# A change to a kernel

A Trainium2 kernel in raw Bass. Each change is traced through the code before it is run; then its result is given, and at the end why.

## The inputs

From the reference program:

~~~python
kernel_name = 'mk_flamingo_gated_d4_seqx_r8_3b4ec9'
~~~

The reference program's inputs, by name, type and shape:

~~~text
x: float32 [4, 512, 128]
ctx_1024: float32 [4, 77, 128]
mask_Bx1xSxS2_ff0: float32 [4, 1, 512, 77]
mask_1x1xSxS2_ik1: int32 [1, 1, 512, 77]
mask_Bx1x1xS2_fk0: float32 [4, 1, 1, 77]
g_xattn: float32 [4]
g_ffn: float32 [4]
L0_xattn_Wq: float32 [128, 128]
L0_xattn_bq: float32 [128]
L0_xattn_Wk: float32 [128, 128]
L0_xattn_bk: float32 [128]
L0_xattn_Wv: float32 [128, 128]
L0_xattn_bv: float32 [128]
L0_xattn_Wo: float32 [128, 128]
L0_xattn_bo: float32 [128]
L0_ffn_w_gate: float32 [352, 128]
L0_ffn_w_up: float32 [352, 128]
L0_ffn_w_down: float32 [128, 352]
L1_xattn_wo_w: float32 [128, 128]
L1_xattn_wo_b: float32 [128]
L1_ffn_router_w: float32 [8, 128]
L1_ffn_router_b: float32 [8]
L1_ffn_w1: float32 [8, 128, 512]
L1_ffn_b1: float32 [8, 512]
L1_ffn_w2: float32 [8, 512, 128]
L1_ffn_b2: float32 [8, 128]
L1_ffn_gamma: float32 [128]
L1_ffn_beta: float32 [128]
L2_xattn_Wq: float32 [8, 8]
L2_xattn_Wk: float32 [8, 8]
L2_xattn_Wv: float32 [8, 8]
L2_xattn_Wo: float32 [128, 128]
L2_xattn_bo: float32 [128]
L2_ffn_weight: float32 [128, 128]
L2_ffn_bias: float32 [128]
L3_xattn_WQ: float32 [128, 128]
L3_xattn_WK: float32 [128, 128]
L3_xattn_WV: float32 [128, 128]
L3_xattn_WO: float32 [128, 128]
L3_ffn_router_w: float32 [16, 128]
L3_ffn_bias: float32 [16]
L3_ffn_gate_w: float32 [16, 128, 128]
L3_ffn_up_w: float32 [16, 128, 128]
L3_ffn_down_w: float32 [16, 128, 128]
L3_ffn_sh_gate_w: float32 [128, 256]
L3_ffn_sh_up_w: float32 [128, 256]
L3_ffn_sh_down_w: float32 [256, 128]
~~~

## The kernel

This version passes the check below. Parts that the changes do not touch are left out, as marked.

~~~python
from contextlib import ExitStack
import numpy as np
import concourse.bass as bass
from concourse import mybir
F32 = mybir.dt.float32
F32R = mybir.dt.float32r
BF16 = mybir.dt.bfloat16
I32 = mybir.dt.int32
ALU = mybir.AluOpType
ACT = mybir.ActivationFunctionType
AX_X = mybir.AxisListType.X
RMAX = bass.bass_isa.ReduceOp.max
B, S, D = 4, 512, 128
K = 77
H, DH = 16, 8
P = 128
TPB = S // P
T = B * TPB
L = 4
N = L * B
G = 4
HG = H // G
GK = HG * K
FI = 352
# ... lines 25 to 32 left out
VC = 18
NV = 4 * G
# ... lines 35 to 61 left out
def program(nc, a, out):
    with ExitStack() as ctx:
        def sb(name, shape, dt=F32):
            return ctx.enter_context(nc.sbuf_tensor(name, shape, dt))
        def sem(name):
            return ctx.enter_context(nc.semaphore(name))
        ps = ctx.enter_context(nc.psum_tensor("ps", [P, 8, 512], F32))
# ... lines 69 to 71 left out
        ident = sb("ident", [P, P])
        identb = sb("identb", [P, P], BF16)
        wp = sb("wp", [P, 11, P])
        cst = sb("cst", [P, 97])
        headsel, groupsel, pick = cst[:, 0:16], cst[:, 16:20], cst[:, 20:21]
        bq, bk, b1 = cst[:, 21:25], cst[:, 25:29], cst[:, 29:33]
        l2rep = cst[:, 33:57].rearrange("p (w e) -> p w e", w=3)
        gates, wr, rbias = cst[:, 57:65], cst[:, 65:81], cst[:, 81:97]
        l2w = sb("l2w", [P, 3, P])
        rows = sb("rows", [P, 8, D])
# ... lines 82 to 101 left out
        nhv = sb("nhv", [P, T])
# ... lines 103 to 133 left out
        with ExitStack() as lent:
            QG = lent.enter_context(nc.sbuf_tensor("QG", [P, 3, G, S], F32R))
# ... lines 136 to 138 left out
        with ExitStack() as lent:
            KG = lent.enter_context(nc.sbuf_tensor("KG", [P, 3, G, GK], F32R))
# ... lines 141 to 148 left out
        VN = sb("VN", [P, 3, NV, VC])
        early = ExitStack()
        def early_sb(name, shape, dt=F32):
            return early.enter_context(nc.sbuf_tensor(name, shape, dt))
        m1s = early_sb("m1s", [P, S])
        rep = early_sb("rep", [P, GK], F32R)
# ... lines 155 to 164 left out
        with ExitStack() as lent:
            qh = lent.enter_context(nc.sbuf_tensor("qh", [P, 2, 2, 2 * FI], F32))
# ... lines 167 to 180 left out
        k_parts = nc.dram_tensor("k_parts", [N, 2, P, GK], F32, kind="Internal").ap()
        c_parts = nc.dram_tensor("c_parts", [B, NE, S], F32, kind="Internal").ap()
        v_parts = nc.dram_tensor("v_parts", [L, P, B, NV * VC], F32, kind="Internal").ap()
        ld_ident, ld_const, ld_ctx, ld_w, ld_w2, ld_ffn, ld_moe, ld_m1 = [sem(n) for n in (
            "ld_ident", "ld_const", "ld_ctx", "ld_w", "ld_w2", "ld_ffn", "ld_moe", "ld_m1")]
        ld_x = [sem(f"ld_x{b}") for b in range(B)]
# ... lines 187 to 193 stand in the diff
        v_biased = sem("v_biased")
        wq_ready, wqT_ps, wqT_ready, tg_ready = [sem(n) for n in (
            "wq_ready", "wqT_ps", "wqT_ready", "tg_ready")]
        km_ready, m1_taken, m3_scaled, m3_rows, moe_split, moe_lo = [sem(n) for n in (
            "km_ready", "m1_taken", "m3_scaled", "m3_rows", "moe_split", "moe_lo")]
        stats_ready, xn_ready, rstd_ready, xT_ps, xT_ready = [sem(n) for n in (
            "stats_ready", "xn_ready", "rstd_ready", "xT_ps", "xT_ready")]
        q_ps, q_hi, q_lo = sem("q_ps"), sem("q_hi"), sem("q_lo")
        qg_in, kg_in, mg_in, vn_in = [[sem(f"{n}{r}") for r in range(3)] for n in ("qg_in", "kg_in", "mg_in", "vn_in")]
        s_ps, max_done, m_split, mT_ps, mT_ready, st_ps, exp_done, pv_done, o_out, oT_ps, att_done, \
            attT_ps, attT_ready, y_ps, y_done = [sem(n) for n in (
                "s_ps", "max_done", "m_split", "mT_ps", "mT_ready", "st_ps", "exp_done", "pv_done", "o_out",
                "oT_ps", "att_done", "attT_ps", "attT_ready", "y_ps", "y_done")]
        xq_done, xqT_ps, xqT_ready, gu_ps, silu_done, h_done, hq_done, hqT_ps, hqT_ready, f0_ps, \
            f0_done = [sem(n) for n in (
                "xq_done", "xqT_ps", "xqT_ready", "gu_ps", "silu_done", "h_done", "hq_done",
                "hqT_ps", "hqT_ready", "f0_ps", "f0_done")]
        h1_ps, h1_ready, f1_ps, f1_read = [sem(n) for n in ("h1_ps", "h1_ready", "f1_ps", "f1_read")]
        am_part, am_all, w8_done, w8T_ps, w8T_ready, x8_done, x8T_ps, x8T_ready, f2_ps, f2_read = [
            sem(n) for n in ("am_part", "am_all", "w8_done", "w8T_ps", "w8T_ready", "x8_done",
                             "x8T_ps", "x8T_ready", "f2_ps", "f2_read")]
        xlo_done, rt_ps, rt_sig, c_done, cT_ps, cT_ready = [sem(n) for n in (
            "xlo_done", "rt_ps", "rt_sig", "c_done", "cT_ps", "cT_ready")]
        g3_ps, u3_ps, s3_done, sc_done, a1_done, h_hi, h_lo, x_final, stored = [sem(n) for n in (
            "g3_ps", "u3_ps", "s3_done", "sc_done", "a1_done", "h_hi", "h_lo", "x_final", "stored")]
        hi3_ready = sem("hi3_ready")
        y3_ready, yT3_ps, dw_hi, dw_lo = sem("y3_ready"), sem("yT3_ps"), sem("dw_hi"), sem("dw_lo")
        c_out = [sem(f"c_out{b}") for b in range(B)]
        cb_in = [sem(f"cb_in{r}") for r in range(CRING)]
        hq_scaled = sem("hq_scaled")
        am_w_part, am_w_all = sem("am_w_part"), sem("am_w_all")
        f3_step, ld_down, ld_ffn1, o_zero = sem("f3_step"), sem("ld_down"), sem("ld_ffn1"), sem("o_zero")
# ... lines 226 to 230 left out
        def wq_of(l): return [wp[:, 0, :], ident[:, :], l2w[:, 0, :], wp[:, 6, :]][l]
        def wk_of(l): return [wp[:, 1, :], ident[:, :], l2w[:, 1, :], wp[:, 7, :]][l]
        def wv_of(l): return [wp[:, 2, :], ident[:, :], l2w[:, 2, :], wp[:, 8, :]][l]
# ... lines 234 to 247 left out
        def _(sp):
            sp.dma_start(ctxT[:, :], a["ctxT"]).then_inc(ld_ctx, 16)
            sp.dma_start(wp[:, 0:3, :], a["wp"][:, 0:3, :]).then_inc(ld_w, 16)
# ... lines 251 to 260 stand in the diff
                sp.wait_ge(km_ready, n + 1)
                sp.dma_start(k_parts[n, 0], kmH[:, n % 2, :].bitcast(F32)).then_inc(k_out[n % 2], 16)
                sp.dma_start(k_parts[n, 1], kmL[:, n % 2, :].bitcast(F32)).then_inc(k_out[n % 2], 16)
            def keys_in(n):
# ... lines 265 to 267 left out
                for part in range(3):
                    sp.dma_start(KG[32 * part:32 * part + 32, n % 3, :, :].bitcast(F32),
                                 k_parts[n, part % 2].rearrange("(g r) k -> r g k", g=G)).then_inc(kg_in[n % 3], 16)
            def values_out(l):
                sp.wait_ge(v_evac, l + 1)
                if l == 0:
                    sp.wait_ge(v_biased, 1)
                sp.wait_ge(v_fill[l], 16)
                for h, k0, k1, j, r0 in RUNS:
                    m, c = PAIRS.index((h // 2, j)), h % 2 * DH
                    sp.dma_start(v_parts[l, r0:r0 + k1 - k0].rearrange("r n (g m c) -> r (n g) m c", g=G, m=4)[:, :, m, c:c + DH],
                                 vs[k0:k1, l * B:(l + 1) * B, :].rearrange("k n (g h d) -> k (n g) h d", h=HG, d=DH)[:, :, h, :]).then_inc(v_out[l], 16)
            def values_in(n):
                if n >= 3:
                    sp.wait_ge(pv_done, NV * (n - 2))
                sp.wait_ge(v_out[n // B], 16 * len(RUNS))
                sp.dma_start(VN[:, n % 3, :, :].rearrange("p c d -> p (c d)"), v_parts[n // B, :, n % B]).then_inc(vn_in[n % 3], 16)
            def queries_in(n):
# ... lines 286 to 292 left out
                for part in range(3):
                    sp.dma_start(QG[32 * part:32 * part + 32, n % 3, :, :].bitcast(F32),
                                 q_parts[n, part // 2].rearrange("(g r) q -> r g q", g=G)).then_inc(qg_in[n % 3], 16)
            def maxima_in(n):
                sp.wait_ge(mT_ready, n + 1)
                for g in range(G):
                    sp.dma_start(QG[98:106, n % 3, g, :].bitcast(F32), mT[32 * g:32 * g + 32, n % 2, :].bitcast(F32)).then_inc(mg_in[n % 3], 16)
            def store(b):
                sp.wait_ge(x_final, b + 1)
# ... lines 302 to 309 stand in the diff
                    sp.dma_start(m1s[:, 0:GK], a["rep"]).then_inc(ld_m1, 16)
                elif i <= B:
# ... lines 312 to 317 stand in the diff
            keys_out(1)
            keys_in(1)
# ... lines 320 to 330 stand in the diff
            sp.dma_start(w2s[:, :, :], a["w2"].rearrange("(c p) d -> p c d", p=P)).then_inc(ld_ffn1, 16)
            sp.dma_start(w8[:, :], a["w8"]).then_inc(ld_ffn1, 16)
            for l in range(L):
                if l == 2:
                    sp.wait_ge(f1_ps, B)
                    sp.dma_start(mst[:, :, :], a["moe_gate"]).then_inc(ld_moe, 16)
                    sp.dma_start(low[:, :, :], a["low"].partition_broadcast(P)).then_inc(ld_moe, 16)
                for k in range(-2, B):
                    if k + 2 < B and l * B + k + 2 >= 2:
                        queries_in(l * B + k + 2)
                    if l == 0 and k in (-1, 1, 3):
# ... lines 342 to 348 stand in the diff
                        sp.dma_start(mst[:, :, :], a["moe_up"]).then_inc(ld_moe, 16)
                    if k >= 0 and l * B + k + 3 < N:
                        keys_out(l * B + k + 3)
                        keys_in(l * B + k + 3)
                    if k == 0 and l + 1 < L:
                        sp.dma_start(v_parts[l + 1], a["vn"].unsqueeze(1).to_broadcast([P, B, NV * VC])).then_inc(v_fill[l + 1], 16)
                    if k == 1 and l + 1 < L:
# ... lines 356 to 360 left out
            def weights_in(b, e):
# ... lines 362 to 370 left out
                sp.dma_start(cb[:, k % CRING, :], c_parts[b, e].partition_broadcast(P)).then_inc(cb_in[k % CRING], 16)
# ... lines 372 to 376 left out
            store(B - 1)
            sp.wait_ge(stored, 16 * B)
        @block.gpsimd
# ... lines 380 to 394 stand in the diff
                if n >= 2:
                    pool.wait_ge(k_out[n % 2], 32 * (n // 2))
                for dst, src in ((kmH, kcH), (kmL, kcL)):
                    last = pool.tensor_tensor(
                        dst[:, n % 2, :].rearrange("p (h k) -> p h k", k=K),
                        src[:, l, b * K:(b + 1) * K].bitcast(F32).unsqueeze(1).to_broadcast([P, HG, K]),
                        groupsel[:, :].unsqueeze(2).to_broadcast([P, HG, K]), ALU.mult)
                last.then_inc(km_ready, 1)
# ... lines 403 to 409 left out
            def mask_parts(i):
                pool.wait_ge(ld_m1, 16 * (i + 1))
                if i == 0:
                    pool.tensor_copy(rep[:, :], m1s[:, 0:GK]).then_inc(m1_taken, 1)
                elif i <= B:
                    hi, lo = m1_of(i - 1)
                    link(pool.tensor_copy(hi[:, (i - 1) % 2, :], m1s[:, :]))
                    pool.tensor_tensor(lo[:, (i - 1) % 2, :], m1s[:, :], hi[:, (i - 1) % 2, :].bitcast(F32), ALU.subtract).then_inc(m1_taken, 1)
                else:
                    pool.tensor_scalar(m2T[:, :], m1s[:, :].bitcast(I32), 0.0, -1e20, ALU.is_equal, ALU.mult).then_inc(m1_taken, 1)
            def last_masks():
                pool.wait_ge(ld_const, 48)
                link(pool.tensor_scalar(m3f[:, :, :], m3f[:, :, :], -1e9 / SCALE[3], None, ALU.mult))
                link(pool.tensor_copy(m3h[:, :, :], m3f[:, :, :]))
                link(pool.tensor_scalar(m3h[:, :, :], m3h[:, :, :].bitcast(F32), pick[:, 0:1], None, ALU.mult))
                pool.tensor_tensor(m3f[:, :, :], m3f[:, :, :], m3h[:, :, :].bitcast(F32), ALU.subtract).then_inc(m3_scaled, 1)
                pool.wait_ge(m3_scaled, 1)
            def mask_rows(n):
                pool.wait_ge(st_ps, NCH * (n - 2))
                pool.wait_ge(rstd_ready, ln_count[0])
                pool.wait_ge(m_split, n - 1)
                pool.tensor_copy(KG[96:98, n % 3, :, :].rearrange("p g (h k) -> p (g h) k", k=K),
                                 m3f[96:98, n % B, :].unsqueeze(1).to_broadcast([2, H, K])).then_inc(m3_rows, 1)
# ... lines 433 to 439 left out
            def split_down(j):
# ... lines 441 to 443 left out
                s = slice(6 * j, 6 * j + 6)
                pool.tensor_copy(dwH[:, s, :], dwS[:, s, :]).then_inc(dw_hi, 1)
# ... lines 446 to 455 stand in the diff
                    link(pool.tensor_tensor(t, t, y, ALU.mult))
                    link(pool.tensor_scalar(t, t, 1.5, None, ALU.add))
# ... lines 458 to 477 stand in the diff
                    n = l * B + k
                    if l == 1 and k == -2:
# ... lines 480 to 500 left out
                    if k >= 1:
                        refine(k - 1)
                    if l == 3 and 1 <= k <= 3:
                        split_down(k - 1)
                if l == 0:
                    for j in range(T // 2):
                        h = fh[:, j % 2, :, :].rearrange("p t (n e) -> p (t n) e", e=16)
                        v, magic = [qh[:, j % 2, k, :].rearrange("p (n e) -> p n e", e=16) for k in range(2)]
# ... lines 509 to 511 left out
                        pool.tensor_tensor(h, v, hscale[:, j % 2, :].unsqueeze(2).to_broadcast([P, 44, 16]),
                                           ALU.mult).then_inc(hq_done, 1)
                        if j >= 3 and j % 2 == 1:
                            refine((j - 3) // 2)
                    refine(B - 1)
                if l == 1:
                    for norm, k in LN_ORDER[4 * B:6 * B]:
                        refine(k)
                if l == 2:
                    pool.wait_ge(am_part, 1)
                    pool.partition_all_reduce(am[:, 2:3], am[:, 0:1], P, RMAX).then_inc(am_all, 1)
                    for k in range(B):
                        refine(k)
                if l == 3:
                    for n, (b, e) in enumerate(STEPS):
                        if e < NE:
# ... lines 528 to 530 left out
                            pool.tensor_tensor(sg[:, n % 2, :], sg[:, n % 2, :], cb[:, k % CRING, :], ALU.mult).then_inc(sc_done, 1)
        @block.scalar
        def _(act):
# ... lines 534 to 546 stand in the diff
                               bias=bk[:, l:l + 1]).then_inc(k_hi, 1)
                act.wait_ge(kv_ps, 2 * l + 2)
                dst = vs[:, l * B:(l + 1) * B, :]
# ... lines 550 to 555 stand in the diff
                    act.activation(hi3[:, b, :], ps[:, 6 + b % 2, :], ACT.Identity)
                act.activation(xnT[:, b, :], ps[:, 6 + b % 2, :], ACT.Identity).then_inc(xT_ready, 1)
            def sums_out(n, h):
# ... lines 559 to 572 left out
            def attention(l):
                def xT_one(b):
                    act.wait_ge(xT_ps, nT(2 * l, b) + 1)
                    act.activation(xnT[:, b, :], ps[:, 2, :], ACT.Copy).then_inc(xT_ready, 1)
                def q_one(b):
                    n = l * B + b
                    act.wait_ge(q_ps, n + 1)
                    if n >= 2:
                        act.wait_ge(q_out[n % 2], 32 * (n // 2))
                    act.activation(hiT[:, n % 2, :], ps[:, 2, :], ACT.Identity, bias=bq[:, l:l + 1]).then_inc(q_hi, 1)
# ... lines 583 to 593 left out
                        act.wait_ge(pv_done, 4 * quads_with(q - PTR))
                    act.activation(PT[0:w, q % PTR, :], ps[0:w, 4 + q % 2, :], ACT.Exp, scale=SCALE[l]).then_inc(exp_done, 1)
                if l == 3:
# ... lines 597 to 608 stand in the diff
                        if c == 0 and 0 <= k and k + 2 < B:
                            xT_one(k + 2)
                        if c == 2 and 0 <= k and k + 2 < B:
                            q_one(k + 2)
# ... lines 613 to 616 left out
                        if c == 7 and 1 <= k <= last:
# ... lines 618 to 620 left out
                        if c == 1 and 1 <= k <= last:
                            sums_out(l * B + k - 1, 1)
                        if l == 3 and k in (2, 3):
                            if c == (10, 5)[k - 2]:
                                ffn_input_out(k - 2, 2)
                            if c == (11, 9)[k - 2]:
                                router_out(slice((k - 2) * TPB, (k - 1) * TPB), 2)
# ... lines 628 to 720 left out
        def _(dve):
# ... lines 722 to 752 left out
            def keys_and_values(l):
                dve.wait_ge(k_hi, l + 1)
                dve.scalar_tensor_tensor(out=kcL[:, l, :], in0=ps[:, 4 + l % 2, 0:B * K], scalar=bk[:, l:l + 1],
                                         in1=kcH[:, l, :].bitcast(F32), op0=ALU.add,
                                         op1=ALU.subtract).then_inc(k_lo, 1)
            def bias_values():
                dve.wait_ge(v_evac, 1)
                dve.wait_ge(ld_rows, 16)
                dve.tensor_tensor(vs[:, 0:B, :], vs[:, 0:B, :],
                                  rows[0:K, R_BV:R_BV + 1, :].to_broadcast([K, B, D]), ALU.add).then_inc(v_biased, 1)
# ... lines 763 to 778 left out
            def statistics(src, b):
                tiles = range(b * TPB, (b + 1) * TPB)
                s = slice(b * TPB, (b + 1) * TPB)
                for i in tiles:
                    ins = dve.bn_stats(st[:, i, :], src[:, i, :])
                link(ins)
                for i in tiles:
                    ins = dve.bn_aggr(mv[:, i, :], st[:, i, :])
                link(ins)
                dve.tensor_scalar(nhv[:, s], mv[:, s, 1], EPS, -0.5, ALU.add, ALU.mult)
                link(dve.tensor_scalar(var[:, s], mv[:, s, 1], EPS, None, ALU.add))
                dve.tensor_scalar(rs[:, s].bitcast(I32), var[:, s].bitcast(I32), -0.5, RSQRT_GUESS,
                                  ALU.mult, ALU.add).then_inc(stats_ready, 1)
            def apply(src, n, b):
                dve.wait_ge(rstd_ready, LN_ORDER.index((n, b)) + 1)
# ... lines 794 to 796 left out
            def normalise_batch(stage, b):
                apply(x, stage + (stage > 3), b).then_inc(xn_ready, 1)
# ... lines 799 to 806 left out
            def normalise(n, h):
# ... lines 808 to 812 left out
                dve.tensor_tensor(att[:, :, 64 * h:64 * h + 64].rearrange("p t (s h d) -> p t s h d", s=4, h=2),
                                  o[:, :, 0:16].rearrange("p (t s) (h d) -> p t s h d", s=4, h=2),
                                  rden[:, h, :, :].rearrange("p (t s) h -> p t s h", s=4).unsqueeze(4).to_broadcast([P, TPB, 4, 2, DH]),
                                  ALU.mult).then_inc(att_done, 1)
            def last_residual(b):
# ... lines 818 to 820 left out
                dve.scalar_tensor_tensor(out=xs, in0=ps[:, tail_bank(n, 1), :].rearrange("p (t d) -> p t d", d=D), scalar=tg[:, 3:4], in1=xs,
                                         op0=ALU.mult, op1=ALU.add).then_inc(y_done, 1)
# ... lines 823 to 831 left out
            def route(b, part):
# ... lines 833 to 877 left out
                if part == 9:
                    link(dve.reciprocal(norm, norm))
                    link(dve.tensor_scalar(norm, norm, 2.5, None, ALU.mult))
                if part == 10:
                    dve.tensor_tensor(c, c, norm.unsqueeze(2).to_broadcast([P, TPB, NE]), ALU.mult).then_inc(c_done, 1)
# ... lines 883 to 886 left out
            def attention(l):
                def q_rest(b):
                    n = l * B + b
                    dve.wait_ge(q_hi, n + 1)
                    if n >= 2:
                        dve.wait_ge(q_out[n % 2], 32 * (n // 2))
                    dve.scalar_tensor_tensor(out=loT[:, n % 2, :], in0=ps[:, 2, :], scalar=bq[:, l:l + 1],
                                             in1=hiT[:, n % 2, :].bitcast(F32), op0=ALU.add,
                                             op1=ALU.subtract).then_inc(q_lo, 1)
                def maximum(b, i, g):
                    n = l * B + b
                    u = n * 4 * TPB + i * G + g
# ... lines 899 to 901 left out
                    dve.tensor_reduce(mraw[:, n % 2, i, g * HG:(g + 1) * HG],
                                      ps[:, u % 2, 0:GK].rearrange("p (h k) -> p h k", k=K), AX_X, ALU.max).then_inc(max_done, 1)
                def residual_read(b):
# ... lines 905 to 908 left out
                    bo = rows[:, (R_BO0, R_BO1, R_BO2)[l], :].unsqueeze(1).to_broadcast([P, TPB, D])
                    dve.tensor_tensor(yb[:, :, :], y, bo, ALU.add).then_inc(y_done, 1)
                def residual(b):
# ... lines 912 to 917 left out
                    link(dve.scalar_tensor_tensor(out=xs, in0=yb[:, :, :], scalar=gate, in1=xs, op0=ALU.mult, op1=ALU.add))
                    next_input(2 * l, b)
                def after(k, c):
                    if c == 9 and k - 2 >= 0 and l < 3:
                        normalise_batch(2 * l + 1, k - 2)
                        if l == 2:
                            amax(k - 2)
                    if c == 2 and k - 2 >= 0 and l == 3:
                        normalise_batch(7, k - 2)
                    if k == 3 and l == 3:
                        if c == 0:
                            scores_out(slice(0, TPB))
# ... lines 930 to 933 left out
                    if c == 9 and k == 0:
                        normalise_batch(2 * l, 3)
                    if c == 9 and k == -1 and l in (0, 2):
                        normalise_batch(2 * l, 2)
# ... lines 938 to 941 left out
                def amax(b):
                    dve.wait_ge(xn_ready, LN_OF[4] + b + 1)
# ... lines 944 to 956 stand in the diff
                for k in range(-1, B + (l < 3)):
                    for c in range(NCH):
                        if 0 <= k + 1 < B and c <= 5:
                            for u in range(3 * c, min(3 * c + 3, 4 * TPB)):
                                maximum(k + 1, u // G, u % G)
                        if c == 3 and 0 <= k and k + 2 < B:
                            q_rest(k + 2)
# ... lines 964 to 973 left out
                    if k == B and l in (1, 2):
                        normalise_batch(2 * l + 1, B - 1)
                        if l == 2:
                            amax(B - 1)
            def ffn0():
                def hidden(j):
# ... lines 980 to 983 left out
                    dve.tensor_tensor(h, ps[:, 2:4, 0:FI], fsg[:, :, :], ALU.mult).then_inc(h_done, 1)
                    dve.wait_ge(h_done, j + 1)
                    v = h.rearrange("p t (n e) -> p (t n) e", e=16)
                    quant4(v, None, 44, scale=hscale[:, j % 2, :], work=qh[:, j % 2, :, :]).then_inc(hq_scaled, 1)
                    dve.wait_ge(hq_scaled, j + 1)
                def residual(b):
                    xs = x[:, b * TPB:(b + 1) * TPB, :]
                    dve.wait_ge(f0_ps, b + 1)
                    dve.scalar_tensor_tensor(out=xs, in0=ps[:, 6 + b % 2, :].rearrange("p (t d) -> p t d", d=D),
                                             scalar=tg[:, 4:5], in1=xs, op0=ALU.mult, op1=ALU.add).then_inc(f0_done, 1)
                    dve.wait_ge(f0_done, b + 1)
                    next_input(1, b)
                for j in range(T // 2 + 2):
                    if j < T // 2:
                        hidden(j)
                    if j == 0:
                        normalise_batch(1, B - 1)
# ... lines 1001 to 1004 left out
                    if j >= 4 and j % 2 == 0:
                        normalise_batch(2, (j - 4) // 2)
            def ffn1():
                for b in range(B):
                    s = slice(b * TPB, (b + 1) * TPB)
                    y = ps[:, 4 + b % 2, :].rearrange("p (t d) -> p t d", d=D)
                    dve.wait_ge(f1_ps, b + 1)
                    dve.tensor_tensor(yb[:, :, :], y, rows[:, R_B2, :].unsqueeze(1).to_broadcast([P, TPB, D]), ALU.add).then_inc(f1_read, 1)
                    dve.wait_ge(f1_read, b + 1)
                    link(dve.tensor_tensor(xn[:, s, :], xn[:, s, :], yb[:, :, :], ALU.add))
                    statistics(xn, b)
                    if b >= 1:
                        inner_norm_residual(b - 1)
                    if b >= 2:
                        normalise_batch(4, b - 2)
# ... lines 1020 to 1028 left out
            def ffn2():
# ... lines 1030 to 1033 left out
                def residual(b):
                    xs = x[:, b * TPB:(b + 1) * TPB, :]
                    y = ps[:, 6 + b % 2, :].rearrange("p (t d) -> p t d", d=D)
                    fb = rows[:, R_FB2, :].unsqueeze(1).to_broadcast([P, TPB, D])
                    dve.wait_ge(f2_ps, b + 1)
                    dve.scalar_tensor_tensor(out=y8[:, :, :], in0=y, scalar=am[:, 6:7], in1=fb, op0=ALU.mult, op1=ALU.add).then_inc(f2_read, 1)
                    dve.wait_ge(f2_read, b + 1)
                    link(dve.scalar_tensor_tensor(out=xs, in0=y8[:, :, :], scalar=tg[:, 6:7], in1=xs, op0=ALU.mult, op1=ALU.add))
                    next_input(5, b)
                for b in range(B + 1):
# ... lines 1044 to 1051 left out
                    if b >= 2:
                        normalise_batch(6, b - 2)
            def ffn3():
# ... lines 1055 to 1057 left out
                def residual(b):
                    xs = x[:, b * TPB:(b + 1) * TPB, :]
                    dve.wait_ge(yT3_ps, b + 1)
                    dve.scalar_tensor_tensor(out=xs, in0=ps[:, 4 + b, :].rearrange("p (t d) -> p t d", d=D),
                                             scalar=tg[:, 7:8], in1=xs, op0=ALU.mult, op1=ALU.add).then_inc(x_final, 1)
# ... lines 1063 to 1069 left out
                normalise_batch(7, 2)
                for n, (b, e) in enumerate(STEPS):
# ... lines 1072 to 1078 left out
                    dve.tensor_tensor(hc[:, n % 3, :], ps[:, 2 + n % 2, :], sg[:, n % 2, :], ALU.mult).then_inc(a1_done, 1)
# ... lines 1080 to 1083 left out
                    if n == 1:
                        scores_out(slice(TPB, 2 * TPB))
                    if n >= 1:
                        hidden_low(n - 1)
                    if n == LATE_X:
                        normalise_batch(7, 3)
                    if n - 1 in INPUT_AT:
                        input_low(INPUT_AT[n - 1])
                    if n == ROUTER_AT + 1:
                        scores_out(slice(2 * TPB, 4 * TPB))
                    if n in ROUTE_AT:
                        route(*ROUTE_AT[n])
                    if n in RESIDUAL_AT:
                        residual(RESIDUAL_AT[n])
                hidden_low(NS - 1)
# ... lines 1099 to 1110 stand in the diff
        @block.tensor
        def _(pe):
            def keys_and_values(l):
                if l == 2:
                    pe.wait_ge(l2w_ready, 1)
                if l >= 2:
                    pe.wait_ge(k_lo, l - 1)
                    pe.wait_ge(v_evac, l - 1)
                pe.matmul(ps[:, 4 + l % 2, 0:B * K], wk_of(l), ctxT[:, :], start=True, stop=True).then_inc(kv_ps, 1)
                for b in range(B):
                    ins = pe.matmul(ps[0:K, 6 + l % 2, b * D:(b + 1) * D], ctxT[:, b * K:(b + 1) * K], wv_of(l), start=True, stop=True)
                ins.then_inc(kv_ps, 1)
            pe.wait_ge(ld_ctx, 16)
# ... lines 1124 to 1129 stand in the diff
                if b >= 2:
                    pe.wait_ge(xT_ready, nT(t, b) - 1)
                for i in range(TPB):
                    ins = pe.transpose(ps[:, 6 + b % 2, i * P:(i + 1) * P], xn[:, b * TPB + i, :], ident[:, :])
                ins.then_inc(xT_ps, 1)
            def ffn_input(b, bank):
                pe.wait_ge(xn_ready, 4 * 7 + b + 1)
                for i in range(TPB):
                    ins = pe.transpose(ps[:, bank, i * P:(i + 1) * P], xn[:, b * TPB + i, :], ident[:, :])
# ... lines 1139 to 1145 left out
            def turn_weights(b):
                pe.wait_ge(c_done, b + 1)
                pe.transpose(ps[0:TPB * NE, (2, 7, 7, 4)[b], 0:P],
                             cmb[:, b * TPB:(b + 1) * TPB, :].rearrange("p t e -> p (t e)"), ident[:, :]).then_inc(cT_ps, 1)
            def turn_sums(n, h):
# ... lines 1151 to 1155 left out
                for i in range(TPB):
                    ins = pe.transpose(ps[:, tail_bank(n, h), i * P:i * P + 114], o_sb[0:114, h, i * P:(i + 1) * P], ident[0:114, 0:114])
                ins.then_inc(oT_ps, 1)
            def att_transposed(n):
                pe.wait_ge(att_done, 2 * n + 2)
                for i in range(TPB):
                    ins = pe.transpose(ps[:, tail_bank(n, 1), i * P:(i + 1) * P], att[:, i, :], ident[:, :])
# ... lines 1163 to 1168 left out
            def attention(l):
                def turn_input(b):
                    n = l * B + b
                    pe.wait_ge(xn_ready, 4 * (2 * l) + b + 1)
                    if b == 1:
                        pe.wait_ge(q_lo, n)
                    elif b >= 2:
                        pe.wait_ge(mT_ready, n - 1)
                    for k in range(TPB):
                        ins = pe.transpose(ps[:, 2, k * P:(k + 1) * P], xn[:, b * TPB + k, :], ident[:, :])
                    ins.then_inc(xT_ps, 1)
                def queries(b):
                    pe.wait_ge(xT_ready, nT(2 * l, b) + 1)
                    pe.matmul(ps[:, 2, :], wq_of(l), xnT[:, b, :], start=True, stop=True).then_inc(q_ps, 1)
                def scores(b, i, g):
                    n = l * B + b
                    u = n * 4 * TPB + i * G + g
                    q = slice(i * P, (i + 1) * P)
# ... lines 1187 to 1197 left out
                    o = ps[:, u % 2, 0:GK]
                    ins = pe.matmul(o, QG[0:KS, n % 3, g, q], KG[0:KS, n % 3, g, :], start=True, stop=l not in (1, 2))
# ... lines 1200 to 1206 left out
                def turn_maxima(b):
# ... lines 1208 to 1213 left out
                    pe.transpose(ps[:, 2, 0:P], mhl[:, :, :, :, :].rearrange("p g s h i -> p (g s h i)"), ident[:, :]).then_inc(mT_ps, 1)
                def turned_scores(b, c):
# ... lines 1216 to 1222 left out
                    o, r = ps[0:w, 4 + q % 2, :], slice(r0, r0 + w)
                    ins = pe.matmul(o, KG[:, n % 3, g, r], QG[:, n % 3, g, :], start=True, stop=l not in (1, 2))
# ... lines 1225 to 1231 left out
                def weighted_sums(b, f, s):
# ... lines 1233 to 1238 left out
                    for i, t, j in QUADS[s]:
                        g, p0 = 2 * f + i, 32 * (2 * i + t)
                        q = n * NCH + pos_of(g, j)
                        pe.matmul(ps[p0:p0 + VC, 6 + f, :], VN[:, n % 3, g * 4 + PAIRS.index((t, j)), :], PT[:, q % PTR, :],
                                  start=s == 0, stop=s == 1, skip_group_check=True).then_inc(pv_done, 1)
                if l == 1:
                    pe.wait_ge(f0_done, B)
                if l == 2:
# ... lines 1247 to 1263 stand in the diff
                            turn_input(k + 2)
                        if 0 <= k + 1 < B and c <= 5:
                            for u in range(3 * c, min(3 * c + 3, 4 * TPB)):
                                scores(k + 1, u // G, u % G)
                        if c == 2 and 0 <= k and k + 2 < B:
                            queries(k + 2)
# ... lines 1270 to 1298 left out
            def ffn0():
                pe.wait_ge(y_done, B)
                pe.wait_ge(wq_ready, 3)
                for w in range(2):
                    for c, (f0, fw) in enumerate(FQ):
                        pe.transpose(ps[:, 4 + w, f0:f0 + fw], wst[0:fw, w, c, :], ident[0:fw, 0:fw])
                wd = wst[:, 2, :, :].rearrange("p c k -> p (c k)")
                for c, (f0, fw) in enumerate(FQ):
                    ins = pe.transpose(ps[0:fw, 6, c * P:(c + 1) * P], wd[:, f0:f0 + fw], ident[:, :])
                ins.then_inc(wqT_ps, 1)
                pe.wait_ge(wqT_ready, 1)
                def input_transposed(b):
# ... lines 1311 to 1313 left out
                    for i in range(TPB):
                        ins = pe.transpose(ps[:, 6 + b % 2, i * P:(i + 1) * P], xn[:, b * TPB + i, :], ident[:, :])
                    ins.then_inc(xqT_ps, 1)
                def up(i):
                    b, q = i // TPB, slice(i % TPB * P, (i % TPB + 1) * P)
# ... lines 1319 to 1374 left out
            def ffn2():
                pe.wait_ge(w8_done, 1)
                pe.transpose(ps[:, 5, 0:64].bitcast(BF16), w8b[:, :], identb[:, :]).then_inc(w8T_ps, 1)
# ... lines 1378 to 1464 left out
def layout(i):
# ... lines 1466 to 1472 left out
    kinit = np.zeros((32, G, GK), f)
    kinit[2:10] = -(np.arange(8)[:, None] % HG == owner).astype(f)[:, None, :]
    vn = np.zeros((P, NV, VC), f)
# ... lines 1476 to 1478 left out
    a = dict(
        x=i["x"],
        ident=np.eye(P, dtype=f),
# ... lines 1482 to 1486 left out
        rows=np.stack([i["L0_xattn_bv"], i["L0_xattn_bo"], i["L1_xattn_wo_b"], i["L1_ffn_b2"][0],
                       i["L1_ffn_gamma"], i["L1_ffn_beta"], i["L2_xattn_bo"], i["L2_ffn_bias"]]),
        kinit=kinit,
# ... lines 1490 to 1497 left out
        vn=vn.reshape(P, NV * VC),
# ... lines 1499 to 1525 left out
~~~

## The check

Each version is built for the chip and then run in the instruction-level simulator with its race detector on. The run must end, and the outputs must be finite and agree with the reference within bounds. A version can fail by a data race, a semaphore race, a deadlock, NaN or inf, wrong values, a read of memory that it has not written, or a refusal by the build. The simulator fills memory that was never written with NaN and refuses most reads of bytes that still belong to an earlier tile.

## Change 1, to the kernel above

~~~diff
--- before.py
+++ after.py
@@ -187,7 +187,7 @@
         ld_neg, neg_in, ld_rows = sem("ld_neg"), sem("neg_in"), sem("ld_rows")
         v_fill, v_out = [sem(f"v_fill{l}") for l in range(L)], [sem(f"v_out{l}") for l in range(L)]
         q_out, k_out = [sem(f"q_out{r}") for r in range(2)], [sem(f"k_out{r}") for r in range(2)]
-        const_set = sem("const_set")
+        const_set, ones_set = sem("const_set"), sem("ones_set")
         dve_chain, act_chain, pool_chain = sem("dve_chain"), sem("act_chain"), sem("pool_chain")
         l2w_ready, kv_ps, k_hi, k_lo, v_evac = [sem(n) for n in (
             "l2w_ready", "kv_ps", "k_hi", "k_lo", "v_evac")]
@@ -251,10 +251,15 @@
             for b in range(B):
                 sp.dma_start(x[:, b * TPB:(b + 1) * TPB, :],
                              a["x"][b].rearrange("(t p) d -> p t d", p=P)).then_inc(ld_x[b], 16)
+            kst = qh[0:32, :, :, :].rearrange("p a b c -> p (a b c)")[:, 0:G * GK]
+            sp.dma_start(kst, a["kinit"].rearrange("p g k -> p (g k)")).then_inc(ld_neg, 16)
             sp.dma_start(wp[:, 3:11, :], a["wp"][:, 3:11, :]).then_inc(ld_w2, 16)
+            sp.wait_ge(ld_neg, 16)
+            for r in range(3):
+                sp.dma_start(KG[96:P, r, :, :].rearrange("p g k -> p (g k)").bitcast(F32), kst).then_inc(neg_in, 16)
             for w in range(2):
                 sp.dma_start(wst[:, w, 0:2, :], a["wgu"][w, 0:256, :].rearrange("(c p) k -> p c k", p=P)).then_inc(ld_ffn, 16)
-                sp.wait_ge(const_set, 1)
+                sp.wait_ge(const_set, 3)
                 sp.dma_start(wst[0:96, w, 2, :], a["wgu"][w, 256:352, :]).then_inc(ld_ffn, 16)
             sp.dma_start(wst[:, 2, :, :].rearrange("p c k -> p (c k)")[:, 0:FI], a["wd"]).then_inc(ld_ffn, 16)
             def keys_out(n):
@@ -302,8 +307,6 @@
                 sp.dma_start(out[b].rearrange("(t p) d -> p t d", p=P),
                              x[:, b * TPB:(b + 1) * TPB, :]).then_inc(stored, 16)
             def next_mask(i):
-                if i == 0:
-                    sp.wait_ge(const_set, 4)
                 if i >= 1:
                     sp.wait_ge(m1_taken, i)
                 if i == 0:
@@ -312,6 +315,8 @@
                     sp.dma_start(m1s[0:K, :], a["m1T"][i - 1]).then_inc(ld_m1, 16)
                 else:
                     sp.dma_start(m1s[0:K, :].bitcast(I32), a["m2T"]).then_inc(ld_m1, 16)
+            sp.wait_ge(const_set, 3)
+            next_mask(0)
             keys_out(0)
             keys_in(0)
             queries_in(0)
@@ -320,11 +325,11 @@
             queries_in(1)
             values_out(0)
             values_in(0)
+            maxima_in(0)
             values_in(1)
             keys_out(2)
             keys_in(2)
             values_in(2)
-            next_mask(0)
             sp.dma_start(m3f[:, :, :], a["m3"].partition_broadcast(P)).then_inc(ld_const, 16)
             sp.dma_start(repb[:, :], a["repb"]).then_inc(ld_const, 16)
             sp.dma_start(w1s[:, :], a["w1"]).then_inc(ld_ffn1, 16)
@@ -342,7 +347,7 @@
                         next_mask((k + 3) // 2)
                     if l == 1 and k in (-2, 0):
                         next_mask(4 + (k + 2) // 2)
-                    if 0 <= k + 1 < B:
+                    if 0 <= k + 1 < B and l * B + k + 1 > 0:
                         maxima_in(l * B + k + 1)
                     if l == 2 and k == 1:
                         sp.wait_ge(moe_lo, 1)
@@ -380,15 +385,19 @@
         def _(pool):
             link = linker(pool, pool_chain)
             pool.memset(wst[:, 0:2, 2, :], 0.0).then_inc(const_set, 1)
-            pool.wait_ge(const_set, 1)
-            pool.memset(QG[96:P, :, :, :].bitcast(F32), 1.0).then_inc(const_set, 1)
-            pool.wait_ge(const_set, 2)
+            pool.memset(m1s[:, :], 0.0).then_inc(const_set, 1)
             pool.memset(PT[:, :, :], 0.0).then_inc(const_set, 1)
             pool.wait_ge(const_set, 3)
-            pool.memset(m1s[:, :], 0.0).then_inc(const_set, 1)
+            pool.memset(QG[96:P, 1:3, :, :].bitcast(F32), 1.0).then_inc(const_set, 1)
             pool.wait_ge(const_set, 4)
-            pool.wait_ge(ld_ident, 16)
-            pool.tensor_copy(identb[:, :], ident[:, :]).then_inc(const_set, 1)
+            pool.wait_ge(ld_const, 16)
+            for w in range(3):
+                last = pool.tensor_tensor(
+                    l2w[:, w, :].rearrange("p (h e) -> p h e", e=DH),
+                    l2rep[:, w:w + 1, :].to_broadcast([P, H, DH]),
+                    headsel[:, :].unsqueeze(2).to_broadcast([P, H, DH]), ALU.mult)
+            last.then_inc(l2w_ready, 1)
+            pool.wait_ge(l2w_ready, 1)
             def key_rows(n):
                 l, b = n // B, n % B
                 pool.wait_ge(k_lo, l + 1)
@@ -446,10 +455,10 @@
                 pool.wait_ge(dw_hi, j + 1)
                 pool.tensor_tensor(dwL[:, s, :], dwS[:, s, :], dwH[:, s, :].bitcast(F32), ALU.subtract).then_inc(dw_lo, 1)
             ln_count = [0]
-            def refine(b):
-                s = slice(b * TPB, (b + 1) * TPB)
+            def refine(b, nb=1):
+                s = slice(b * TPB, (b + nb) * TPB)
                 v, t, y = nhv[:, s], nt[:, s], rs[:, s]
-                ln_count[0] += 1
+                ln_count[0] += nb
                 pool.wait_ge(stats_ready, ln_count[0])
                 for step in range(3):
                     link(pool.tensor_tensor(t, v, y, ALU.mult))
@@ -458,20 +467,14 @@
                     ins = pool.tensor_tensor(y, y, t, ALU.mult)
                     if step < 2:
                         link(ins)
-                ins.then_inc(rstd_ready, 1)
+                ins.then_inc(rstd_ready, nb)
             pool.wait_ge(ld_const, 16)
             refine(0)
             key_rows(0)
-            refine(1)
+            refine(1, 3)
             key_rows(1)
-            refine(2)
-            refine(3)
-            for w in range(3):
-                last = pool.tensor_tensor(
-                    l2w[:, w, :].rearrange("p (h e) -> p h e", e=DH),
-                    l2rep[:, w:w + 1, :].to_broadcast([P, H, DH]),
-                    headsel[:, :].unsqueeze(2).to_broadcast([P, H, DH]), ALU.mult)
-            last.then_inc(l2w_ready, 1)
+            pool.wait_ge(ld_ident, 16)
+            pool.tensor_copy(identb[:, :], ident[:, :]).then_inc(const_set, 1)
             key_rows(2)
             for l in range(L):
                 for k in range(-2, B + 1):
@@ -534,13 +537,6 @@
             link = linker(act, act_chain)
             act.dma_start(cst[:, :], a["cst"]).then_inc(ld_const, 16)
             act.dma_start(ident[:, :], a["ident"]).then_inc(ld_ident, 16)
-            act.dma_start(rows[:, :, :], a["rows"].partition_broadcast(P)).then_inc(ld_rows, 16)
-            kst = qh[0:32, :, :, :].rearrange("p a b c -> p (a b c)")[:, 0:G * GK]
-            act.dma_start(kst, a["kinit"].rearrange("p g k -> p (g k)")).then_inc(ld_neg, 16)
-            act.dma_start(v_parts[0], a["vn"].unsqueeze(1).to_broadcast([P, B, NV * VC])).then_inc(v_fill[0], 16)
-            act.wait_ge(ld_neg, 16)
-            for r in range(3):
-                act.dma_start(KG[96:P, r, :, :].rearrange("p g k -> p (g k)").bitcast(F32), kst).then_inc(neg_in, 16)
             def kv_out(l):
                 act.wait_ge(kv_ps, 2 * l + 1)
                 act.activation(kcH[:, l, :], ps[:, 4 + l % 2, 0:B * K], ACT.Identity,
@@ -550,6 +546,10 @@
                 act.activation(dst, ps[0:K, 6 + l % 2, :].rearrange("p (b d) -> p b d", b=B), ACT.Identity).then_inc(v_evac, 1)
             act.wait_ge(ld_const, 16)
             kv_out(0)
+            act.dma_start(rows[:, :, :], a["rows"].partition_broadcast(P)).then_inc(ld_rows, 16)
+            act.dma_start(v_parts[0], a["vn"].unsqueeze(1).to_broadcast([P, B, NV * VC])).then_inc(v_fill[0], 16)
+            kv_out(1)
+            kv_out(2)
             def xT_out(t, b):
                 act.wait_ge(xT_ps, nT(t, b) + 1)
                 if t == 7:
@@ -597,12 +597,13 @@
                     last = B - 1
                 else:
                     last = B
-                for b in range(2):
-                    xT_one(b)
-                    q_one(b)
+                xT_one(0)
+                q_one(0)
                 if l == 0:
-                    for layer in range(1, L):
-                        kv_out(layer)
+                    kv_out(3)
+                xT_one(1)
+                q_one(1)
+                if l == 0:
                     act.activation(tg[:, :], gates, ACT.Tanh).then_inc(tg_ready, 1)
                 for k in range(-1, last + 1):
                     for c in range(NCH):
@@ -944,13 +945,12 @@
                     link(dve.tensor_reduce(am[:, 8 + b:9 + b], xn[:, b * TPB:(b + 1) * TPB, :].rearrange("p t d -> p (t d)"),
                                            AX_X, ALU.max, apply_absolute_value=True))
                 q_rest(0)
-                q_rest(1)
                 if l == 0:
                     bias_values()
-                    for layer in range(1, L):
-                        keys_and_values(layer)
+                    keys_and_values(3)
                     dve.wait_ge(v_evac, L)
-                    dve.memset(ps[:, 6:8, :], 0.0).then_inc(o_zero, 1)
+                    dve.memset(ps[:, 7, :], 0.0).then_inc(o_zero, 1)
+                q_rest(1)
                 if l == 2:
                     weight8_magnitude()
                     inner_norm_residual(3)
@@ -1099,12 +1099,16 @@
                 residual(B - 1)
             dve.wait_ge(ld_const, 16)
             keys_and_values(0)
-            for b in range(B):
+            for b in range(1, B):
                 dve.wait_ge(ld_x[b], 16)
                 statistics(x, b)
-                if 1 <= b < 3:
-                    normalise_batch(0, b - 1)
-            dve.wait_ge(const_set, 5)
+                if b == 1:
+                    keys_and_values(1)
+            keys_and_values(2)
+            normalise_batch(0, 0)
+            dve.wait_ge(v_evac, 3)
+            dve.memset(ps[:, 6, :], 0.0).then_inc(o_zero, 1)
+            normalise_batch(0, 1)
             for l in range(L):
                 attention(l)
                 (ffn0, ffn1, ffn2, ffn3)[l]()
@@ -1124,6 +1128,8 @@
             pe.wait_ge(ld_w, 16)
             keys_and_values(0)
             pe.wait_ge(ld_ident, 16)
+            keys_and_values(1)
+            keys_and_values(2)
             def xn_transposed(t, b):
                 pe.wait_ge(y_done, B * (t // 2 + 1))
                 pe.wait_ge(xn_ready, 4 * t + b + 1)
@@ -1247,17 +1253,19 @@
                     pe.wait_ge(f1_read, B)
                 if l == 3:
                     pe.wait_ge(f2_read, B)
-                for b in range(2):
-                    turn_input(b)
-                    queries(b)
+                turn_input(0)
+                queries(0)
                 if l == 0:
                     pe.wait_ge(ld_w2, 16)
-                    for layer in range(1, L):
-                        keys_and_values(layer)
+                    keys_and_values(3)
+                turn_input(1)
+                queries(1)
+                if l == 0:
                     pe.wait_ge(k_lo, L)
                     pe.wait_ge(neg_in, 48)
+                    pe.wait_ge(ones_set, 1)
                     pe.wait_ge(const_set, 5)
-                    pe.wait_ge(o_zero, 1)
+                    pe.wait_ge(o_zero, 2)
                 for k in range(-1, B + (l < 3)):
                     for c in range(NCH):
                         if c == 0 and 0 <= k and k + 2 < B:
~~~

### Trace

1. The diff, in order.
- Semaphores: `ones_set` is added beside `const_set`.
- SP start: the `kinit` load into `kst` (`qh[0:32]`, `ld_neg`) and three copies into `KG[96:P, r]` (`neg_in`) move here from ACT; the `wst[0:96, w, 2]` load waits for `const_set` 3, not 1.
- `next_mask` loses `wait_ge(const_set, 4)` for i = 0.
- `next_mask(0)` moves before `keys_out(0)`, behind `const_set` 3.
- `maxima_in(0)` moves to just after `values_in(0)`; the old `next_mask(0)` goes.
- The SP loop skips `maxima_in` for index 0.
- Pool start: memsets of `wst`, `m1s`, `PT`, then `QG[96:P, 1:3]` only; the `l2w` products move here; the `identb` copy leaves.
- `refine` gains `nb`: slice, `ln_count`, `stats_ready` wait.
- `rstd_ready` rises by `nb`; calls become `refine(0)`, `refine(1, 3)`; the `identb` copy follows `key_rows(1)`.
- ACT loses the `rows`, `kinit`, `v_parts[0]` and `KG` DMAs at its start.
- ACT: `rows` and `v_parts[0]` follow `kv_out(0)`, then `kv_out(1)`, `kv_out(2)`.
- ACT attention: `kv_out(3)` between `q_one(0)` and `xT_one(1)`.
- DVE attention: `keys_and_values(3)`, a memset of bank 7 only, then `q_rest(1)`.
- DVE start: statistics for b = 1..3 only, `keys_and_values(1)` and `(2)`, `normalise_batch(0, 0)`, a memset of bank 6, `normalise_batch(0, 1)`; the `const_set` 5 wait goes.
- PE start: `keys_and_values(1)` and `(2)` after `ld_ident`.
- PE attention: `keys_and_values(3)` between batches 0 and 1; waits on `ones_set` 1 and `o_zero` 2.

2. `const_set` on Pool: `wst` gives 1, `m1s` 2, `PT` 3, the `QG` memset 4, the `identb` copy 5. The first three increments come with no wait between them. Can a wait be met by the wrong ones? Value 3 therefore covers the `wst` and `m1s` memsets before SP loads into the bytes that they set. The fifth increment follows `pool.wait_ge(const_set, 4)`, so PE's wait for 5 is well defined.

3. `stats_ready`: its only printed increment is the last line of `statistics`, `.then_inc(stats_ready, 1)`. Before the change the start loop ran b = 0..3, four increments. Now `for b in range(1, B)` runs b = 1, 2, 3: values 1, 2, 3. No hunk adds `statistics(x, 0)` on DVE or an equivalent on another engine; the ACT start after the change holds two loads, then `kv_out(0)`. The `ld_x[0]` wait leaves with that trip.

4. Pool, `refine(0)`: `ln_count` becomes 1, `s = slice(0, 4)`, and it waits `stats_ready >= 1`. Which call meets that wait? `statistics(x, 1)`, whose slice is `slice(4, 8)`. It writes `nhv[:, 4:8]`, `var[:, 4:8]`, `rs[:, 4:8]`. The first instruction of `refine(0)` is `pool.tensor_tensor(t, v, y, ALU.mult)` with `v = nhv[:, 0:4]` and `y = rs[:, 0:4]`. Who writes those columns? Ahead of this read only `statistics` for b = 0 could, `nhv` through `dve.tensor_scalar(nhv[:, s], ...)`. The next such call is `next_input` inside attention's `residual`, which lies behind `normalise_batch(0, 0)`, itself waiting on `rstd_ready` from this `refine(0)`. `nhv = sb("nhv", [P, T])` is a plain allocation. The product reads columns 0 to 3 of `nhv` and `rs` before any instruction has written them.

5. Is that read reached, or does something stop earlier? Pool needs `const_set` 4, `ld_const` 16, `l2w_ready` 1: its own work and ACT's first DMA. At that time `ld_const` has one increment in flight; the `m3f` and `repb` loads come on SP behind `keys_out(0)`, which waits for `km_ready` from `key_rows(0)`, later than `refine(0)`. DVE needs `k_hi` 1 from `kv_out(0)`, which needs `kv_ps` 1 from PE after `ld_ctx` and `ld_w`; then `ld_x[1]`. All are met, so the read happens on every schedule.

6. Other early accesses that could come before it. PE `keys_and_values(1)` writes banks 5 and 7 from `ident` and `ctxT`, behind `ld_ident` and `ld_ctx`; layer 0 used banks 4 and 6, so ACT's reads of those lie in other banks. `keys_and_values(2)` writes banks 4 and 6 again, behind `k_lo >= 1`, `v_evac >= 1` and `l2w_ready >= 1`: DVE's read of bank 4 and ACT's of bank 6 are complete, and ACT's read of bank 4 precedes `k_hi` 1, which DVE awaited. DVE `keys_and_values(1)` reads bank 5 after `k_hi` 2, when ACT has moved to bank 7.

7. The `kst` path: the load increments `ld_neg` by 16, SP waits for 16, and the three copies give `neg_in` 48, the value PE waits for. The Trainium skill, DMA: Bandwidth & Descriptors, states that a dependent DMA must wait for the first one's full completion count; `sp.wait_ge(ld_neg, 16)` does so. `qh` and `KG` come from `lent` scopes whose overlaps are left out. The `rows` load remains covered by `dve.wait_ge(ld_rows, 16)` in `bias_values`, the `v_parts[0]` fill by `sp.wait_ge(v_fill[l], 16)`.

8. What follows if the unwritten read were let through as NaN? `refine(0)` raises `rstd_ready` to 1. `refine(1, 3)` sets `ln_count` to 4 and waits `stats_ready >= 4`, while DVE has produced 3. DVE runs `normalise_batch(0, 0)`, the bank 6 memset behind `v_evac` 3, then `normalise_batch(0, 1)`, whose `apply` waits for `rstd_ready` at the index of (0, 1) plus 1, at least 2. That value comes only from `ins.then_inc(rstd_ready, nb)` at the end of `refine(1, 3)`. Pool waits for DVE and DVE for Pool: a cycle, later than the read of step 4 in Pool's own order. `normalise_batch(0, 0)` also reads `x` and statistics of batch 0 with no `ld_x[0]` wait left on DVE.

9. `ones_set`: it is declared and PE runs `pe.wait_ge(ones_set, 1)`, but no added line increments it, and the name is new, so unchanged lines cannot. That wait never passes. To match, the memset now covers `QG[96:P, 1:3]`, and rows 96 up of slot 0 get no ones; only `maxima_in(0)` writes rows 98 to 105 there. `o_zero` does reach 2 by its two memsets in principle: bank 6 after `v_evac` 3, bank 7 after `v_evac` 4, which follows ACT's read of layer 3's values.

10. Ranking. Three faults are certain on every schedule: the read of unwritten `nhv[:, 0:4]` and `rs[:, 0:4]` in `refine(0)`, the `stats_ready`/`rstd_ready` cycle, and the `ones_set` wait with no producer. The read comes first: it precedes `refine(1, 3)` on Pool, and PE reaches `ones_set` only after `turn_input(0)`, which needs `xn_ready` 1, downstream of `refine(0)`. If the simulator lets NaN flow instead of refusing, or the build finds the waits that cannot be met, the report is a deadlock. The forecast is failure at the read of never-written memory, with deadlock the close alternative.

Verdict before the run: it reads memory that it has not written, or goes out of bounds (chance of passing: 2 in 100).

### Result

The version read memory that it had not written, or went out of bounds.

~~~text
RuntimeError: Attempt to read data for sbuf tensor nhv (id: 32) accessed memory that's uninitialized
~~~

## Trying a fix

Steps 3 and 4 found it: `nhv` in the message is what `refine(0)` reads in columns 0 to 3, left unwritten by `for b in range(1, B)`. Batch 0 statistics must return first. Step 9's `ones_set` needs a producer too: ones in `QG` slot 0.

~~~diff
--- before.py
+++ after.py
@@ -1098,4 +1098,7 @@
                 hidden_low(NS - 1)
                 residual(B - 1)
+            dve.memset(QG[96:P, 0, :, :].bitcast(F32), 1.0).then_inc(ones_set, 1)
+            dve.wait_ge(ld_x[0], 16)
+            statistics(x, 0)
             dve.wait_ge(ld_const, 16)
             keys_and_values(0)
~~~

Batch 0 now gives `stats_ready` 1 and batches 1 to 3 bring it to 4, so both refines have their data. The ones precede PE's scores through `ones_set`, and `maxima_in(0)` follows those scores through `mT_ready`. What remains is risk in left-out lines: memory shared with `QG` or `qh`, and Pool's loop against the earlier `maxima_in(0)`. These looked sound in the printed order, so a pass is likely. Chance of passing: 83 in 100.

The patched version passed the check.

The run confirms the patch: with both producers in place it passed, though not on a chip. It cures the fault and keeps the hoisted loads, the joined `refine(1, 3)` and the moved layers. Neither of the two additions was tested alone. It gives up nothing the change set out to do; the ones could also come from Pool, behind its `const_set` waits, which was not tried. The forecast's view of `QG`, `qh` and Pool's loop rested partly on left-out lines.

## Why change 1 failed

`stats_ready` counts calls, not batches, so a wait for value v protects a slice only if the call that writes the slice is among the first v calls. For `refine(0)` the first call must be batch 0; for `refine(1, 3)`, which waits for 4, the order of the four start calls does not matter. The rule comes from the code; the simulator adds that most reads of unwritten bytes are refused. In the original kernel the loop started at b = 0, so the first increment followed the write of columns 0 to 3.

On a chip. By the code, the failing version would compute on leftover SBUF bytes and then hang with `stats_ready` at 3 (not run).

The trace in hindsight. Step 4 decided it, with step 3's count behind it. Its exclusion of `next_input` as an earlier writer rested on a left-out body, step 8's "at least 2" on the left-out `LN_ORDER`, and step 7 left the `lent` overlaps open. Step 9 is wrong that only `maxima_in(0)` writes rows 98 to 105 of slot 0: the calls for n = 3, 6 and so on write them too, since the slot is `n % 3`. Its finding on `ones_set` does not depend on that. The first result settles step 10's doubt: the simulator refuses the read before any deadlock is reported. The hangs of steps 8 and 9 were never seen in a run; the patched version has neither.

To carry over. When a change narrows a producer loop or hoists one trip out of it, list which call now gives each value of its counting semaphore and check that the slice read behind each wait was written by the calls counted up to the value waited for. Check also that every new semaphore that is waited on has an increment.
